# A change to a kernel

A Trainium2 kernel in raw Bass. Each change is traced through the code before it is run; then its result is given, and at the end why.

## The inputs

From the reference program:

~~~python
kernel_name = 'mk_adj_ffn_d2_adj_r2_7f5fae'
~~~

The reference program's inputs, by name, type and shape:

~~~text
x: float32 [4096, 128]
adj: float32 [4096, 4096]
L0_gnn_W: float32 [128, 128]
L0_gnn_B: float32 [128]
L0_ffn_W_ih: float32 [512, 128]
L0_ffn_W_hh: float32 [512, 128]
L0_ffn_b_ih: float32 [512]
L0_ffn_b_hh: float32 [512]
L0_ffn_W_lin: float32 [2, 128]
L0_ffn_b_lin: float32 [2]
L0_ffn_fw_att: float32 [1, 128]
L0_ffn_bw_att: float32 [1, 128]
L1_gnn_neigh_W: float32 [128, 128]
L1_gnn_lin_W: float32 [128, 256]
L1_ffn_ln1_w: float32 [128]
L1_ffn_ln2_w: float32 [128]
L1_ffn_wq: float32 [128, 128]
L1_ffn_wk: float32 [64, 128]
L1_ffn_wv: float32 [64, 128]
L1_ffn_wo: float32 [128, 128]
L1_ffn_router_w: float32 [8, 128]
L1_ffn_w1: float32 [8, 341, 128]
L1_ffn_w2: float32 [8, 128, 341]
L1_ffn_w3: float32 [8, 341, 128]
~~~

## The kernel

This version passes the check below. Parts that the changes do not touch are left out, as marked.

~~~python
import concourse.bass as bass
from concourse import mybir
from contextlib import ExitStack
import numpy as np
F32 = mybir.dt.float32
BF16 = mybir.dt.bfloat16
F16 = mybir.dt.float16
I32 = mybir.dt.int32
ACT = mybir.ActivationFunctionType
ALU = mybir.AluOpType
AX = mybir.AxisListType
RMAX = bass.bass_isa.ReduceOp.max
P = 128
N = 4096
NT = N // P
G = 512
NG = N // G
TPG = G // P
NHEAD, NKV, HD = 4, 2, 32
# ... lines 20 to 22 left out
VW = 3 * HD + 1
HCH = [(0, 128), (128, 128), (256, HID - 256)]
class Steps:
    def __init__(self, eng, sem, start=0):
        self.eng, self.sem, self.start, self.n = eng, sem, start, 0
# ... lines 28 to 35 left out
class Phase:
# ... lines 37 to 44 left out
    def sb(self, name, shape, dt=F32):
        return self.stack.enter_context(self.nc.sbuf_tensor(f"{self.name}_{name}", shape, dt))
    def ps(self, name, shape, dt=F32):
        return self.stack.enter_context(self.nc.psum_tensor(f"{self.name}_{name}", shape, dt))
    def sem(self, name):
        s = self.nc.alloc_semaphore(f"{self.name}_{name}")
        Phase.used.append(s)
        return s
# ... lines 53 to 86 left out
def normalise(nc, name, T, src, dst, dst_t, rms_weight=None, eps=1e-5, tiles=NT):
    with Phase(nc, name) as ph:
# ... lines 89 to 94 left out
        tp = [ph.ps(f"tp{i}", [P, G]) for i in range(2)]
# ... lines 96 to 153 left out
def project_rows(nc, name, src_t, weight, dst, bias=None):
    with Phase(nc, name) as ph:
        pp = [ph.ps(f"pp{i}", [P, TPG, P]) for i in range(2)]
# ... lines 157 to 183 left out
def neighbour_product(nc, T):
# ... lines 185 to 187 left out
    with Phase(nc, "gnn") as ph:
# ... lines 189 to 191 left out
        acc = [ph.ps(f"acc{i}", [P, G]) for i in range(2)]
        degs = ph.ps("degs", [P, NT])
# ... lines 194 to 257 left out
QUAD = 4
# ... lines 259 to 264 left out
def lstm(nc, T):
    NQ = NT * NT // QUAD
# ... lines 267 to 270 left out
    with Phase(nc, "lstm") as ph:
        wrec = ph.sb("wrec", [P, 2, 4, P], F16)
# ... lines 273 to 278 left out
        c_pair = ph.ps("c_pair", [P, 2])
        c_twice, tanh_c = c_pair[:, 0:1], c_pair[:, 1:2]
        warm = ph.sb("warm", [P, 1])
        h_parts = ph.sb("h_parts", [P, NH, 2], F16)
        gates = [ph.ps(f"gates{b}", [P, P, 3]) for b in range(2)]
        gate_o = [ph.ps(f"gate_o{b}", [P, P]) for b in range(2)]
        largest = ph.sb("largest", [P, 2])
# ... lines 286 to 304 left out
        acc = [ph.ps(f"acc{i}", [P, P]) for i in range(2)]
        tp = ph.ps("tp", [P, P])
# ... lines 307 to 317 left out
        def quad_at(v, period):
            q = v // PERIOD - period
            return q if 0 <= q < NQ else None
        @block.sync
        def _(sp):
            for q in range(NQ):
# ... lines 324 to 381 left out
        def _(act):
# ... lines 383 to 396 left out
            def shift(q, h):
                c = slice(h * HALF, (h + 1) * HALF)
# ... lines 399 to 404 left out
            def beside(v):
# ... lines 406 to 410 left out
                if q is not None and r in (6, 11):
                    h = 0 if r == 6 else 1
                    c = slice(h * HALF, (h + 1) * HALF)
# ... lines 414 to 418 left out
                if q is not None and r in (7, 12):
                    h = 0 if r == 7 else 1
                    c = slice(h * HALF, (h + 1) * HALF)
# ... lines 422 to 434 left out
        def _(dve):
# ... lines 436 to 438 left out
            for g, src in enumerate(GATES):
                cols = slice(src * P, (src + 1) * P)
# ... lines 441 to 445 left out
            nc.vector.tensor_reduce(largest[:, 0:1], wtmp[:, :, :], AX.XY, ALU.max,
                                    apply_absolute_value=True).then_inc(largest_ready, 1)
            dve.wait_ge(largest_of_all, 1)
            s.done(nc.vector.tensor_scalar(scale[:, 0:1].bitcast(I32), largest[:, 1:2].bitcast(I32), 0x7F800000, None,
# ... lines 450 to 480 left out
            def beside(v):
                r = v % PERIOD
                q = quad_at(v, 0)
                if q is not None and r < NPIECE:
                    c = slice(r * PIECE, min((r + 1) * PIECE, G)) if r != NPIECE - 1 else slice(r * PIECE, G)
# ... lines 486 to 490 left out
                if q is not None and NPIECE <= r < NPIECE + QUAD:
                    j = r - NPIECE
                    c = slice(j * P, (j + 1) * P)
# ... lines 494 to 541 left out
        def _(pool):
            pool.wait_ge(largest_ready, 1)
            nc.gpsimd.partition_all_reduce(largest[:, 1:2], largest[:, 0:1], P, RMAX).then_inc(largest_of_all, 1)
# ... lines 545 to 558 left out
def add_sequence_sums(nc, T):
    with Phase(nc, "sums") as ph:
        logit = [ph.ps(f"logit{i}", [P, 2, G]) for i in range(2)]
        back = [ph.ps(f"back{i}", [P, TPG, P]) for i in range(2)]
        wsel = ph.sb("wsel", [P, 2, P])
        one = [ph.sb(f"one{i}", [P, G]) for i in range(2)]
# ... lines 565 to 598 left out
        @block.scalar
        def _(act):
            act.wait_ge(ready, 1)
            for g in range(NG):
                act.wait_ge(logits_ready, g + 1)
                if g >= 2:
                    act.wait_ge(logit_used, g - 1)
                nc.scalar.activation(one[g % 2][:, :], logit[g % 2][:, 1, :], ACT.Identity,
                                     bias=blin[:, 1:2]).then_inc(one_ready, 1)
        @block.vector
        def _(dve):
            s = Steps(dve, chain)
            dve.wait_ge(loaded, 64)
            s.mark(nc.vector.memset(zero[:, :], 0.0))
            for l in range(2):
                s.mark(nc.vector.tensor_scalar(wsel[:, l, :], T.ones[:, :], wlin[:, l:l + 1], 0.5, ALU.mult, ALU.mult))
            s.mark(nc.vector.tensor_scalar(cols[:, 0:2], att[:, :], 0.5, None, ALU.mult))
            s.sync()
            s.mark(nc.vector.tensor_tensor(cols[:, 2:3], cols[:, 0:1], cols[:, 1:2], ALU.subtract))
            nc.vector.tensor_scalar(cols[:, 3:4], cols[:, 0:1], -1.0, None, ALU.mult).then_inc(ready, 1)
            for g in range(NG):
                c = slice(g * G, (g + 1) * G)
                dve.wait_ge(one_ready, g + 1)
                s.done(nc.vector.scalar_tensor_tensor(out=cls[:, :], in0=logit[g % 2][:, 0, :], scalar=blin[:, 0:1],
                                                      in1=one[g % 2][:, :], op0=ALU.add, op1=ALU.is_lt))
                nc.vector.tensor_tensor(w[:, c], cls[:, :], T.hid_t[:, c], ALU.mult).then_inc(logit_used, 1)
                dve.wait_ge(logit_used, g + 1)
                start = 0.0 if g == 0 else inc[:, g * G - 1:g * G]
                s.done(nc.vector.tensor_tensor_scan(out=inc[:, c], data0=w[:, c], data1=zero[:, :],
                                                    initial=start, op0=ALU.add, op1=ALU.add))
            s.done(nc.vector.tensor_tensor(cols[:, 4:5], inc[:, N - 1:N], cols[:, 1:2], ALU.mult))
            def add_back(g):
                dve.wait_ge(transposed, g + 1)
                o = T.x[:, TPG * g:TPG * (g + 1), :]
                nc.vector.tensor_tensor(o, o, back[g % 2][:, :, :], ALU.add).then_inc(added, 1)
            for g in range(NG):
                c = slice(g * G, (g + 1) * G)
                s.done(nc.vector.scalar_tensor_tensor(out=T.hid_t[:, c], in0=inc[:, c], scalar=cols[:, 2:3],
                                                      in1=T.hid_t[:, c], op0=ALU.mult, op1=ALU.add))
                s.done(nc.vector.scalar_tensor_tensor(out=T.hid_t[:, c], in0=w[:, c], scalar=cols[:, 3:4],
                                                      in1=T.hid_t[:, c], op0=ALU.mult, op1=ALU.add))
                nc.vector.tensor_scalar(T.hid_t[:, c], T.hid_t[:, c], cols[:, 4:5], None,
                                        ALU.add).then_inc(update_ready, 1)
                if g >= 1:
                    add_back(g - 1)
            add_back(NG - 1)
def combine_neighbours(nc, T):
    with Phase(nc, "combine") as ph:
        own = [ph.ps(f"own{i}", [P, TPG, P]) for i in range(2)]
        nb = [ph.ps(f"nb{i}", [P, TPG, P]) for i in range(2)]
        lin = ph.sb("lin", [P, 2, P])
        loaded, multiplied, scaled, added = (ph.sem(n) for n in ("loaded", "multiplied", "scaled", "added"))
        block = ph.block()
        @block.sync
        def _(sp):
            sp.dma_start(lin[:, :, :], T.D["lin_w"].rearrange("(a p) o -> p a o", p=P)).then_inc(loaded, 16)
        @block.tensor
        def _(pe):
            pe.wait_ge(loaded, 16)
            for g in range(NG):
                if g >= 2:
                    pe.wait_ge(added, g - 1)
                for k in range(TPG):
                    c = slice((TPG * g + k) * P, (TPG * g + k + 1) * P)
                    nc.tensor.matmul(own[g % 2][:, k, :], T.xn_t[:, c], lin[:, 0, :], start=True, stop=True)
                    last = nc.tensor.matmul(nb[g % 2][:, k, :], T.agg_t[:, c], lin[:, 1, :], start=True, stop=True)
                last.then_inc(multiplied, 1)
        @block.vector
        def _(dve):
            for g in range(NG):
                dve.wait_ge(multiplied, g + 1)
                for k in range(TPG):
                    t = TPG * g + k
                    last = nc.vector.scalar_tensor_tensor(out=T.x[:, t, :], in0=nb[g % 2][:, k, :],
                                                          scalar=T.deg[:, t:t + 1], in1=T.x[:, t, :],
                                                          op0=ALU.mult, op1=ALU.add)
                last.then_inc(scaled, 1)
                dve.wait_ge(scaled, g + 1)
                o = T.x[:, TPG * g:TPG * (g + 1), :]
                nc.vector.tensor_tensor(o, o, own[g % 2][:, :, :], ALU.add).then_inc(added, 1)
# ... lines 679 to 686 stand in the diff
        largest_of_all = ph.sb("largest_of_all", [P, 2])
        largest_ln = ph.sb("largest_ln", [P, 1])
        unscale = ph.sb("unscale", [P, 2])
        scale = ph.sb("scale", [P, 2])
# ... lines 691 to 702 stand in the diff
        tables = [ph.sem(f"tables{i}") for i in range(2)]
        q_projected, k_projected, v_ready = ph.sem("q_projected"), ph.sem("k_projected"), ph.sem("v_ready")
        q_turned_by, k_turned_by, v_stored = ph.sem("q_turned_by"), ph.sem("k_turned_by"), ph.sem("v_stored")
# ... lines 706 to 713 stand in the diff
        @block.sync
        def _(sp):
            sp.dma_start(raw[:, :], T.D["wqk"]).then_inc(w_loaded, 16)
            sp.dma_start(ln[:, :], T.D["ln1"].broadcast_to([P, P])).then_inc(ln_loaded, 16)
            sp.dma_start(wv[:, :], T.D["wv"]).then_inc(wv_loaded, 16)
            def load_tables(g):
                if g >= 2:
                    sp.wait_ge(q_turned_by, g - 1)
                    sp.wait_ge(k_turned_by, g - 1)
# ... lines 723 to 743 stand in the diff
                if g + 2 < NG:
# ... lines 745 to 751 stand in the diff
            pe.wait_ge(weights_ready, 2)
            for g in range(NG):
                x = T.xn_t[:, g * G:(g + 1) * G]
                if g >= 2:
                    pe.wait_ge(q_turned_by, g - 1)
                nc.tensor.matmul(q_plain[g % 2][:, :], wqk[:, 0:NQ], x, start=True, stop=True)
                nc.tensor.matmul(q_turned[g % 2][:, :], wqk[:, NQ:2 * NQ], x, start=True, stop=True).then_inc(q_projected, 1)
                if g >= 2:
                    pe.wait_ge(v_stored, g - 1)
                for t in range(TPG):
                    last = nc.tensor.matmul(vp[g % 2][:, t, :], T.xn_t[:, (TPG * g + t) * P:(TPG * g + t + 1) * P],
                                            wv[:, :], start=True, stop=True)
# ... lines 764 to 779 stand in the diff
            dve.wait_ge(all_ready, 1)
            s.sync()
            s.done(nc.vector.tensor_scalar(unscale[:, :], largest_of_all[:, :], largest_ln[:, :], 2.0 ** -40,
                                           ALU.mult, ALU.max))
            s.done(nc.vector.tensor_scalar(unscale[:, :].bitcast(I32), unscale[:, :].bitcast(I32), 0x7F800000, None,
                                           ALU.bitwise_and))
            s.mark(nc.vector.tensor_scalar(unscale[:, 0:1], unscale[:, 0:1], 2.0 ** -5, None, ALU.mult))
            s.mark(nc.vector.tensor_scalar(unscale[:, 1:2], unscale[:, 1:2], 2.0 ** -4, None, ALU.mult))
            s.sync()
            s.mark(nc.vector.reciprocal(scale[:, :], unscale[:, :]))
            s.mark(nc.vector.scalar_tensor_tensor(out=T.score_unit[:, :], in0=unscale[:, 0:1],
                                                  scalar=float(1.0 / np.sqrt(np.float32(HD))), in1=unscale[:, 1:2],
                                                  op0=ALU.mult, op1=ALU.mult))
            s.sync()
            nc.vector.tensor_scalar(wqk[:, 0:2 * NQ], raw[:, 0:2 * NQ], scale[:, 0:1], None,
                                    ALU.mult).then_inc(weights_ready, 1)
            nc.vector.tensor_scalar(wqk[:, 2 * NQ:], raw[:, 2 * NQ:], scale[:, 1:2], None,
                                    ALU.mult).then_inc(weights_ready, 1)
            def turn(g):
                b = g % 2
                dve.wait_ge(tables[b], 32 * (g // 2 + 1))
                dve.wait_ge(q_projected, g + 1)
                if g >= 2:
                    dve.wait_ge(q_low_ready, g - 1)
                    dve.wait_ge(q_high_ready, g - 1)
                    dve.wait_ge(q_ready, g - 1)
                nc.vector.tensor_tensor(q[b][:, :], q_plain[b][:, :], cos[b][:, :], ALU.mult)
                nc.vector.tensor_tensor(qs[b][:, :], q_turned[b][:, :], sin[b][:, :], ALU.mult).then_inc(q_turned_by, 1)
                dve.wait_ge(k_projected, g + 1)
                if g >= 2:
# ... lines 810 to 824 stand in the diff
                nc.vector.tensor_tensor(k_low[b][:, :], k[b][:, :], k_high[b][:, :], ALU.subtract).then_inc(k_low_ready, 1)
            for g in range(NG):
                turn(g)
                if g >= 1:
                    lows(g - 1)
# ... lines 830 to 854 stand in the diff
    with Phase(nc, "maxima") as ph:
        sc = [ph.ps(f"sc{i}", [P, 2, G]) for i in range(3)]
        flat = ph.ps("flat", [2, NHEAD, G], F16)
        part = ph.sb("part", [P, 2, NHEAD, NG // 2])
        neg = ph.sb("neg", [P, 2, NHEAD])
        halves = [ph.sb(f"halves{i}", [P, TPG, NHEAD, 2], F16) for i in range(2)]
        scored, reduced, neg_ready = ph.sem("scored"), ph.sem("reduced"), ph.sem("neg_ready")
        high_ready, halves_ready = ph.sem("high_ready"), ph.sem("halves_ready")
        flat_ready, placed, split = ph.sem("flat_ready"), ph.sem("placed"), ph.sem("split")
        block = ph.block()
        units = [(g, k, h, c) for g in range(NG) for k in range(TPG) for h in range(NHEAD) for c in range(g // 2 + 1)]
        tiles_done = [sum(NHEAD * (g // 2 + 1) * TPG for g in range(t // TPG)) + NHEAD * (t // TPG // 2 + 1) * (t % TPG + 1)
                      for t in range(NT)]
        @block.tensor
        def _(pe):
            def flatten(g):
                pe.wait_ge(halves_ready, TPG * (g + 1))
                if g >= 1:
                    pe.wait_ge(placed, g)
                for h in range(NHEAD):
                    for k in range(TPG):
                        last = nc.tensor.transpose(flat[:, h, k * P:(k + 1) * P], halves[g % 2][:, k, h, :],
                                                   T.ident16[:, :])
                last.then_inc(flat_ready, 1)
            for u, (g, k, h, c) in enumerate(units):
                if (k, h, c) == (1, 0, 0) and g >= 1:
                    flatten(g - 1)
                if u >= 3:
                    pe.wait_ge(reduced, u - 2)
                t = g * TPG + k
                for j in range(min(2, g + 1 - 2 * c)):
                    s = 2 * c + j
                    o = sc[u % 3][:, j, :]
                    last = nc.tensor.matmul(o, T.qs[h][0:K, t * P:(t + 1) * P], T.ks[h // 2][0:K, s * G:(s + 1) * G],
                                            start=True, stop=(s != g))
                    if s == g:
                        last = nc.tensor.matmul(o, T.ident16[:, :], T.future_keys[:, k, :], start=False, stop=True)
                last.then_inc(scored, 1)
            flatten(NG - 1)
        @block.vector
        def _(dve):
            for u, (g, k, h, c) in enumerate(units):
                w = min(2, g + 1 - 2 * c)
                t = g * TPG + k
                if h == 0 and c == 0 and t >= 2:
                    dve.wait_ge(neg_ready, t - 1)
                dve.wait_ge(scored, u + 1)
                nc.vector.reduce_max(part[:, k % 2, h, c:c + 1], sc[u % 3][:, 0:w, :].rearrange("p a s -> p (a s)"),
                                     AX.X).then_inc(reduced, 1)
                if h == NHEAD - 1 and c == g // 2:
                    dve.wait_ge(reduced, tiles_done[t])
                    if t >= 2:
                        dve.wait_ge(halves_ready, t - 1)
                    nc.vector.tensor_reduce(neg[:, k % 2, :], part[:, k % 2, :, 0:g // 2 + 1], AX.X, ALU.max,
                                            negate=True).then_inc(neg_ready, 1)
                    dve.wait_ge(neg_ready, t + 1)
                    if g >= 2:
                        dve.wait_ge(flat_ready, g - 1)
                    nc.vector.tensor_scalar(halves[g % 2][:, k, :, 0], neg[:, k % 2, :], 1 / MAX_UNIT, None,
                                            ALU.mult).then_inc(high_ready, 1)
                    dve.wait_ge(high_ready, t + 1)
                    nc.vector.scalar_tensor_tensor(out=halves[g % 2][:, k, :, 1], in0=neg[:, k % 2, :],
                                                   scalar=1 / MAX_UNIT, in1=halves[g % 2][:, k, :, 0],
                                                   op0=ALU.mult, op1=ALU.subtract).then_inc(halves_ready, 1)
        @block.gpsimd
        def _(pool):
            def part(i):
                return T.v_parts[:, :, :, i * HD:(i + 1) * HD]
            s = Steps(pool, split)
            s.done(nc.gpsimd.tensor_copy(part(0), T.v[:, :, :, :]))
            s.done(nc.gpsimd.tensor_tensor(T.v[:, :, :, :], T.v[:, :, :, :], part(0), ALU.subtract))
            s.done(nc.gpsimd.tensor_copy(part(1), T.v[:, :, :, :]))
            s.done(nc.gpsimd.tensor_tensor(part(2), T.v[:, :, :, :], part(1), ALU.subtract))
        @block.scalar
        def _(act):
            for g in range(NG):
                act.wait_ge(flat_ready, g + 1)
                for h in range(NHEAD):
                    last = nc.scalar.copy(T.qs[h][3 * HD:3 * HD + 2, g * G:(g + 1) * G], flat[:, h, :])
                last.then_inc(placed, 1)
def attend(nc, T):
    PROB_SHIFT = 8.0
    K = 3 * HD + 2
    NB = 4
    BEHIND = 4
    with Phase(nc, "attend") as ph:
        sc = [ph.ps(f"sc{i}", [P, 2, G]) for i in range(2)]
        heads = [ph.ps(f"heads{h}", [VW, G]) for h in range(NHEAD)]
        exp32 = [T.xn_t[:, i * 2 * G:(i + 1) * 2 * G].rearrange("p (k q) -> p k q", k=2) for i in range(NB)]
        high = [ph.sb(f"high{i}", [P, 2, G], F16) for i in range(NB)]
        low = [ph.sb(f"low{i}", [P, 2, G], F16) for i in range(NB)]
        ot = ph.sb("ot", [VW, NHEAD, G])
        wo = ph.sb("wo", [VW, NHEAD, P + 1])
        inv = ph.sb("inv", [P, 2, NHEAD])
# ... lines 949 to 954 left out
        units = [(g, 2 * pair, h) for g in range(NG) for pair in range(2 * (g + 1)) for h in range(NHEAD)]
        first_of = [units.index((g, 0, 0)) for g in range(NG)] + [len(units)]
        def queries(u):
            g, tile, h = units[u]
            return slice(2 * P if tile == TPG * g + 2 else 0, G)
# ... lines 960 to 965 left out
        def _(sp):
            sp.wait_ge(wo_zeroed, 1)
            for part in range(3):
                sp.dma_start(wo[part * HD:(part + 1) * HD, :, 0:P],
                             T.D["wo"].rearrange("(h d) o -> d h o", d=HD)).then_inc(loaded, 16)
        @block.tensor
        def _(pe):
            def score(u):
# ... lines 974 to 977 left out
                for k in range(2):
                    o = sc[u % 2][:, k, c]
                    last = nc.tensor.matmul(o, T.ks[h // 2][0:K, (tile + k) * P:(tile + k + 1) * P],
                                            T.qs[h][0:K, g * G + c.start:(g + 1) * G],
# ... lines 982 to 986 left out
            def multiply(u):
                g, tile, h = units[u]
                c = queries(u)
                if u == first_of[g] and g >= 1:
                    pe.wait_ge(heads_out, NHEAD * g)
                pe.wait_ge(low_ready, u + 1)
                for k in range(2):
                    values = T.v_parts[:, tile + k, h // 2, :]
                    for part in (high, low):
                        last = nc.tensor.matmul(heads[h][:, c], values, part[u % NB][:, k, c],
# ... lines 997 to 999 left out
            def project(g, k):
                if g * TPG + k >= 2:
                    pe.wait_ge(added, g * TPG + k - 1)
                for h in range(NHEAD):
# ... lines 1004 to 1008 left out
            for u in range(len(units)):
                for k in range(TPG):
                    g = after(u, BEHIND + 2 + k // 2 * 2)
                    if g is not None:
                        if k % 2 == 0:
                            pe.wait_ge(heads_out, NHEAD * (g + 1))
# ... lines 1015 to 1025 left out
            pe.wait_ge(heads_out, NHEAD * NG)
# ... lines 1027 to 1029 left out
        def _(act):
            unit = act.alloc_register("score_unit")
            act.reg_load(unit, T.score_unit[0:1, 0:1].bitcast(I32))
            def heads_away(g):
# ... lines 1034 to 1036 left out
                for h in range(NHEAD):
                    nc.scalar.copy(ot[:, h, :], heads[h][:, :]).then_inc(heads_out, 1)
# ... lines 1039 to 1061 left out
        def _(dve):
            def add_tile(g, k):
# ... lines 1064 to 1071 left out
                for h in range(NHEAD):
# ... lines 1073 to 1075 left out
                    if h < NHEAD - 1:
                        ins.then_inc(head_added, 1)
                        dve.wait_ge(head_added, (NHEAD - 1) * t + h + 1)
# ... lines 1079 to 1096 left out
def route(nc, T):
    with Phase(nc, "route") as ph:
# ... lines 1099 to 1108 left out
        high16 = ph.sb("high16", [P, NT, NE], F16)
        parts = ph.sb("parts", [P, NT, 2, NE])
        lp = ph.ps("lp", [P, NT, NE])
        back = [ph.ps(f"back{i}", [2 * NE, G]) for i in range(2)]
# ... lines 1113 to 1149 left out
        def _(dve):
# ... lines 1151 to 1155 left out
            s.mark(nc.vector.tensor_reduce(T.largest[:, 0:1], T.xn_t[:, 0:N], AX.X, ALU.max,
                                           apply_absolute_value=True))
            for j, (w, w_loaded) in enumerate(((T.w1, w1_loaded), (T.w3, w3_loaded))):
                dve.wait_ge(w_loaded, 16)
                s.mark(nc.vector.tensor_reduce(T.largest[:, 1 + j:2 + j], w[:, :, :], AX.XY, ALU.max,
# ... lines 1161 to 1163 left out
            s.done(nc.vector.tensor_reduce(neg[:, :], logits[:, :, :], AX.X, ALU.max, negate=True))
            nc.vector.tensor_tensor(logits[:, :, :], logits[:, :, :], wide(neg[:, :]), ALU.add).then_inc(less_max_ready, 1)
            dve.wait_ge(exps_ready, 1)
            s.done(nc.vector.tensor_reduce(s1[:, :], e[:, :, :], AX.X, ALU.add))
# ... lines 1168 to 1195 left out
def experts(nc, T, out):
    NC = len(HCH)
    FIRST_AND_OTHERS = (slice(0, 1), slice(1, NE))
    with Phase(nc, "experts") as ph:
        w13 = ph.sb("w13", [P, 2, 2, NE, HID], F16)
        f = [ph.sb(f"f{i}", [P, 2, G], F16) for i in range(2)]
        sel = ph.sb("sel", [P, NE, P], F16)
# ... lines 1203 to 1206 left out
        up = [[ph.ps(f"up{i}{j}", [P, G]) for j in range(2)] for i in range(2)]
        down = [ph.ps(f"down{i}", [P, G]) for i in range(2)]
        spread = ph.ps("spread", [P, G])
        back = ph.ps("back", [P, TPG, P])
# ... lines 1211 to 1363 left out
        def _(pool):
            lead(pool, total_ready)
            nc.gpsimd.partition_all_reduce(top[:, :], T.largest[:, :], P, RMAX).then_inc(top_ready, 1)
# ... lines 1367 to 1406 left out
def program(nc, D, out):
    T = Tensors()
    Phase.used.clear()
    with ExitStack() as ctx:
        def sb(name, shape, dt=F32):
            return ctx.enter_context(nc.sbuf_tensor(name, shape, dt))
        T.x = sb("x", [P, NT, P])
        T.xn = sb("xn", [P, NT, P])
        T.xn_t = sb("xn_t", [P, N + G])
        T.ident = sb("ident", [P, P])
        T.ones = sb("ones", [P, P])
        T.tiny = sb("tiny", [P, 1])
        T.D = D
        with ExitStack() as first:
            ctx_first = first.enter_context
            T.gnn_w = ctx_first(nc.sbuf_tensor("gnn_w", [P, P], F32))
            T.gnn_b = ctx_first(nc.sbuf_tensor("gnn_b", [P, P], F32))
            T.wih = ctx_first(nc.sbuf_tensor("wih", [P, 4 * P], F32))
            T.whh = ctx_first(nc.sbuf_tensor("whh", [P, 4 * P], F32))
            T.bias_rows = ctx_first(nc.sbuf_tensor("bias_rows", [P, 2, 4 * P], F32))
            T.msg = ctx_first(nc.sbuf_tensor("msg", [P, NT, P], F32))
            load_constants(nc, T, D)
            normalise(nc, "norm0", T, T.x, T.xn, T.xn_t)
            project_rows(nc, "message", T.xn_t, T.gnn_w, T.msg, T.gnn_b)
            T.hid_t = ctx_first(nc.sbuf_tensor("hid_t", [P, N], F32))
            lstm(nc, T)
            add_sequence_sums(nc, T)
        with ExitStack() as second:
            def sb2(name, shape, dt=F32):
                return second.enter_context(nc.sbuf_tensor(name, shape, dt))
            T.h = sb2("h", [P, NT, P])
            T.agg_t = sb2("agg_t", [P, N])
            T.deg = sb2("deg", [P, NT])
            T.neigh_w = sb2("neigh_w", [P, P])
            load(nc, "neigh", (T.neigh_w[:, :], D["neigh_w"]))
            normalise(nc, "norm2", T, T.x, T.xn, T.xn_t)
            project_rows(nc, "neigh", T.xn_t, T.neigh_w, T.h)
            neighbour_product(nc, T)
            combine_neighbours(nc, T)
        clear_semaphores(nc)
        normalise(nc, "norm3", T, T.x, T.xn, None)
        with ExitStack() as third:
            def sb3(name, shape, dt=F32):
                return third.enter_context(nc.sbuf_tensor(name, shape, dt))
            with ExitStack() as fourth:
                T.h1 = fourth.enter_context(nc.sbuf_tensor("h1", [P, NT, P], F32))
                T.ln_w = fourth.enter_context(nc.sbuf_tensor("ln_w", [P, P], F32))
                load(nc, "ln1", (T.ln_w[:, :], D["ln1"].broadcast_to([P, P])))
                normalise(nc, "rms1", T, T.xn, T.h1, T.xn_t, rms_weight=T.ln_w, eps=1e-6)
            T.qs = [sb3(f"qs{h}", [P, N], F16) for h in range(NHEAD)]
            T.ks = [sb3(f"ks{h}", [P, N], F16) for h in range(NKV)]
            T.score_unit = sb3("score_unit", [P, 1])
            T.v_parts = sb3("v_parts", [P, NT, NKV, VW], BF16)
            T.ident16 = sb3("ident16", [P, P], F16)
            T.past_queries = sb3("past_queries", [P, TPG, G], BF16)
            with ExitStack() as till_attend:
                T.v = till_attend.enter_context(nc.sbuf_tensor("v", [P, NT, NKV, HD], F32))
                split_heads(nc, T)
                T.future_keys = till_attend.enter_context(nc.sbuf_tensor("future_keys", [P, TPG, G], BF16))
                make_masks(nc, T)
                row_maxima(nc, T)
            attend(nc, T)
        with ExitStack() as fifth:
            T.route_t = fifth.enter_context(nc.sbuf_tensor("route_t", [P, N], F16))
            T.w1, T.w3 = (fifth.enter_context(nc.sbuf_tensor(n, [P, NE, HID], F32)) for n in ("w1", "w3"))
            T.w2 = fifth.enter_context(nc.sbuf_tensor("w2", [P, NE, len(HCH), P], F32))
            T.largest = fifth.enter_context(nc.sbuf_tensor("largest", [P, 3], F32))
            with ExitStack() as sixth:
                T.h2 = sixth.enter_context(nc.sbuf_tensor("h2", [P, NT, P], F32))
                T.ln_w = sixth.enter_context(nc.sbuf_tensor("ln_w2", [P, P], F32))
                load(nc, "ln2", (T.ln_w[:, :], D["ln2"].broadcast_to([P, P])))
                normalise(nc, "rms2", T, T.xn, T.h2, T.xn_t, rms_weight=T.ln_w, eps=1e-6)
            route(nc, T)
            experts(nc, T, out)
def rope_tables():
    inv = 1.0 / 10000.0 ** (np.arange(0, HD, 2, dtype=np.float32) / HD)
    freqs = np.outer(np.arange(N, dtype=np.float32), inv)
    emb = np.concatenate([freqs, freqs], axis=-1)
    cos, sin = np.cos(emb).T, np.sin(emb).T
    sign = np.where(np.arange(HD) < HD // 2, -1.0, 1.0).astype(np.float32)[:, None]
    return np.tile(cos, (P // HD, 1)), np.tile(sin * sign, (P // HD, 1))
def adjacency_blocks(adj):
    return np.ascontiguousarray(adj.reshape(NT, P, NT, P).transpose(0, 3, 2, 1)).reshape(NT, P, NT * P)
def layouts(inputs):
    a = {k: np.asarray(v) for k, v in inputs.items()}
    t = lambda w: np.ascontiguousarray(np.swapaxes(w, -1, -2))
    row = lambda w: np.ascontiguousarray(w.reshape(1, -1))
# ... lines 1494 to 1500 stand in the diff
        "b_ih": row(a["L0_ffn_b_ih"]), "b_hh": row(a["L0_ffn_b_hh"]),
        "neigh_w": t(a["L1_gnn_neigh_W"]), "lin_w": t(a["L1_gnn_lin_W"]),
        "w_lin": t(a["L0_ffn_W_lin"]), "b_lin": row(a["L0_ffn_b_lin"]),
        "fw_att": t(a["L0_ffn_fw_att"]), "bw_att": t(a["L0_ffn_bw_att"]),
        "ln1": row(a["L1_ffn_ln1_w"]), "ln2": row(a["L1_ffn_ln2_w"]),
        "wqk": t(wqk.reshape(-1, P)), "wv": t(a["L1_ffn_wv"]), "wo": t(a["L1_ffn_wo"]),
        "cos": cos, "sin": sin, "router_w": t(a["L1_ffn_router_w"]),
        "w1": t(a["L1_ffn_w1"]), "w2": t(a["L1_ffn_w2"]), "w3": t(a["L1_ffn_w3"]),
    }
def kernel(**inputs):
    import concourse.bacc as bacc
    from concourse.bass_utils import run_bass_kernel_spmd as run
    nc = bacc.Bacc("TRN2", target_bir_lowering=False, num_devices=1)
    arrays = layouts(inputs)
    D = {k: nc.dram_tensor(f"in_{k}", v.shape, mybir.dt.from_np(v.dtype), kind="ExternalInput").ap()
         for k, v in arrays.items()}
    out = nc.dram_tensor("out", [N, P], F32, kind="ExternalOutput").ap()
    program(nc, D, out)
    r = run(nc, [{f"in_{k}": v for k, v in arrays.items()}], core_ids=[0])
    return r.results[0]["out"]
~~~

## The check

Each version is built for the chip and then run in the instruction-level simulator with its race detector on. The run must end, and the outputs must be finite and agree with the reference within bounds. A version can fail by a data race, a semaphore race, a deadlock, NaN or inf, wrong values, a read of memory that it has not written, or a refusal by the build. The simulator fills memory that was never written with NaN and refuses most reads of bytes that still belong to an earlier tile.

## Change 1, to the kernel above

~~~diff
--- before.py
+++ after.py
@@ -679,8 +679,8 @@
 def split_heads(nc, T):
     NQ, NK = NHEAD * HD, NKV * HD
     with Phase(nc, "heads") as ph:
-        raw = ph.sb("raw", [P, 2 * NQ + 2 * NK])
-        wqk = ph.sb("wqk", [P, 2 * NQ + 2 * NK])
+        raw = ph.sb("raw", [P, 2 * NQ + 4 * NK])
+        wqk = ph.sb("wqk", [P, 2 * NQ + 4 * NK])
         wv = ph.sb("wv", [P, NK])
         ln = ph.sb("ln", [P, P])
         largest = ph.sb("largest", [P, 2])
@@ -691,12 +691,12 @@
         cos = [ph.sb(f"cos{i}", [P, G]) for i in range(2)]
         sin = [ph.sb(f"sin{i}", [P, G]) for i in range(2)]
         q, qs = ([ph.sb(f"{n}{i}", [P, G]) for i in range(2)] for n in ("q", "qs"))
-        k, ks = ([ph.sb(f"{n}{i}", [NK, G]) for i in range(2)] for n in ("k", "ks"))
+        k, ks = ([ph.sb(f"{n}{i}", [P, G]) for i in range(2)] for n in ("k", "ks"))
         q_high, q_low = ([ph.sb(f"{n}{i}", [P, G], F16) for i in range(2)] for n in ("q_high", "q_low"))
-        k_high, k_low = ([ph.sb(f"{n}{i}", [NK, G], F16) for i in range(2)] for n in ("k_high", "k_low"))
+        k_high, k_low = ([ph.sb(f"{n}{i}", [P, G], F16) for i in range(2)] for n in ("k_high", "k_low"))
         q_plain = [ph.ps(f"q_plain{i}", [P, G]) for i in range(2)]
         q_turned = [ph.ps(f"q_turned{i}", [P, G]) for i in range(2)]
-        k_plain, k_turned = ph.ps("k_plain", [NK, G]), ph.ps("k_turned", [NK, G])
+        k_plain, k_turned = ph.ps("k_plain", [P, G]), ph.ps("k_turned", [P, G])
         vp = [ph.ps(f"vp{i}", [P, TPG, NK]) for i in range(2)]
         w_loaded, ln_loaded, wv_loaded = ph.sem("w_loaded"), ph.sem("ln_loaded"), ph.sem("wv_loaded")
         chain, largest_ready, all_ready, weights_ready = (ph.sem(n) for n in ("chain", "largest_ready", "all_ready", "weights_ready"))
@@ -706,8 +706,9 @@
         q_ready, k_ready, ones_ready = ph.sem("q_ready"), ph.sem("k_ready"), ph.sem("ones_ready")
         q_high_ready, q_low_ready = ph.sem("q_high_ready"), ph.sem("q_low_ready")
         k_high_ready, k_low_ready = ph.sem("k_high_ready"), ph.sem("k_low_ready")
-        placed = [ph.sem(f"placed{i}") for i in range(2)]
-        PLACED = 16 * 3 * (NHEAD + NKV)
+        q_high_placed, q_low_placed, k_high_placed, k_low_placed = (
+            [ph.sem(f"{n}_placed{i}") for i in range(2)] for n in ("q_high", "q_low", "k_high", "k_low"))
+        ks_ready = ph.sem("ks_ready")
         block = ph.block()
         def rows(i):
             return slice(i * HD, (i + 1) * HD)
@@ -723,21 +724,11 @@
                 sp.dma_start(cos[g % 2][:, :], T.D["cos"][:, g * G:(g + 1) * G]).then_inc(tables[g % 2], 16)
                 sp.dma_start(sin[g % 2][:, :], T.D["sin"][:, g * G:(g + 1) * G]).then_inc(tables[g % 2], 16)
             def place(g):
-                c, done = slice(g * G, (g + 1) * G), placed[g % 2]
+                c = slice(g * G, (g + 1) * G)
                 sp.wait_ge(q_high_ready, g + 1)
                 for h in range(NHEAD):
-                    sp.dma_start(T.qs[h][rows(0), c], q_high[g % 2][rows(h), :]).then_inc(done, 16)
-                    sp.dma_start(T.qs[h][rows(2), c], q_high[g % 2][rows(h), :]).then_inc(done, 16)
-                sp.wait_ge(k_high_ready, g + 1)
-                for h in range(NKV):
-                    sp.dma_start(T.ks[h][rows(0), c], k_high[g % 2][rows(h), :]).then_inc(done, 16)
-                    sp.dma_start(T.ks[h][rows(1), c], k_high[g % 2][rows(h), :]).then_inc(done, 16)
-                sp.wait_ge(q_low_ready, g + 1)
-                for h in range(NHEAD):
-                    sp.dma_start(T.qs[h][rows(1), c], q_low[g % 2][rows(h), :]).then_inc(done, 16)
-                sp.wait_ge(k_low_ready, g + 1)
-                for h in range(NKV):
-                    sp.dma_start(T.ks[h][rows(2), c], k_low[g % 2][rows(h), :]).then_inc(done, 16)
+                    for i in (0, 2):
+                        sp.dma_start(T.qs[h][rows(i), c], q_high[g % 2][rows(h), :]).then_inc(q_high_placed[g % 2], 16)
             load_tables(0)
             load_tables(1)
             for g in range(NG):
@@ -745,7 +736,10 @@
                     load_tables(g + 2)
                 place(g)
             for i in range(2):
-                sp.wait_ge(placed[i], PLACED * (NG // 2))
+                sp.wait_ge(q_high_placed[i], 16 * 2 * NHEAD * (NG // 2))
+                sp.wait_ge(q_low_placed[i], 16 * NHEAD * (NG // 2))
+                sp.wait_ge(k_high_placed[i], 16 * NKV * (NG // 2))
+                sp.wait_ge(k_low_placed[i], 16 * NKV * (NG // 2))
         @block.tensor
         def _(pe):
             pe.wait_ge(wv_loaded, 16)
@@ -764,16 +758,14 @@
                 last.then_inc(v_ready, 1)
                 if g >= 1:
                     pe.wait_ge(k_turned_by, g)
-                nc.tensor.matmul(k_plain[:, :], wqk[:, 2 * NQ:2 * NQ + NK], x, start=True, stop=True)
-                nc.tensor.matmul(k_turned[:, :], wqk[:, 2 * NQ + NK:], x, start=True, stop=True).then_inc(k_projected, 1)
+                nc.tensor.matmul(k_plain[:, :], wqk[:, 2 * NQ:2 * NQ + 2 * NK], x, start=True, stop=True)
+                nc.tensor.matmul(k_turned[:, :], wqk[:, 2 * NQ + 2 * NK:], x, start=True, stop=True).then_inc(k_projected, 1)
         @block.vector
         def _(dve):
             s = Steps(dve, chain)
-            for h in range(NKV):
-                nc.vector.memset(T.ks[h][3 * HD:3 * HD + 2, :], MAX_UNIT)
             dve.wait_ge(w_loaded, 16)
             nc.vector.tensor_reduce(largest[:, 0:1], raw[:, 0:NQ], AX.X, ALU.max, apply_absolute_value=True)
-            nc.vector.tensor_reduce(largest[:, 1:2], raw[:, 2 * NQ:2 * NQ + NK], AX.X, ALU.max,
+            nc.vector.tensor_reduce(largest[:, 1:2], raw[:, 2 * NQ:2 * NQ + 2 * NK], AX.X, ALU.max,
                                     apply_absolute_value=True).then_inc(largest_ready, 1)
             dve.wait_ge(ln_loaded, 16)
             s.mark(nc.vector.tensor_reduce(largest_ln[:, :], ln[:, :], AX.X, ALU.max, apply_absolute_value=True))
@@ -810,15 +802,16 @@
                     dve.wait_ge(k_low_ready, g - 1)
                     dve.wait_ge(k_high_ready, g - 1)
                     dve.wait_ge(k_ready, g - 1)
-                nc.vector.tensor_tensor(k[b][:, :], k_plain[:, :], cos[b][0:NK, :], ALU.mult)
-                nc.vector.tensor_tensor(ks[b][:, :], k_turned[:, :], sin[b][0:NK, :], ALU.mult).then_inc(k_turned_by, 1)
+                nc.vector.tensor_tensor(k[b][:, :], k_plain[:, :], cos[b][:, :], ALU.mult)
+                nc.vector.tensor_tensor(ks[b][:, :], k_turned[:, :], sin[b][:, :], ALU.mult).then_inc(k_turned_by, 1)
             def lows(g):
                 b = g % 2
                 dve.wait_ge(v_ready, g + 1)
                 nc.vector.tensor_copy(T.v[:, TPG * g:TPG * (g + 1), :, :],
                                       vp[b][:, :, :].rearrange("p t (k d) -> p t k d", k=NKV)).then_inc(v_stored, 1)
                 if g >= 2:
-                    dve.wait_ge(placed[b], PLACED * (g // 2))
+                    dve.wait_ge(q_low_placed[b], 16 * NHEAD * (g // 2))
+                    dve.wait_ge(k_low_placed[b], 16 * NKV * (g // 2))
                 dve.wait_ge(q_high_ready, g + 1)
                 nc.vector.tensor_tensor(q_low[b][:, :], q[b][:, :], q_high[b][:, :], ALU.subtract).then_inc(q_low_ready, 1)
                 dve.wait_ge(k_high_ready, g + 1)
@@ -830,25 +823,49 @@
             lows(NG - 1)
         @block.gpsimd
         def _(pool):
+            for h in range(NKV):
+                nc.gpsimd.memset(T.ks[h][3 * HD:3 * HD + 2, :], MAX_UNIT).then_inc(ks_ready, 1)
+            pool.wait_ge(ks_ready, NKV)
             pool.wait_ge(largest_ready, 1)
             nc.gpsimd.partition_all_reduce(largest_of_all[:, :], largest[:, :], P, RMAX).then_inc(all_ready, 1)
             nc.gpsimd.memset(T.v_parts[:, :, :, VW - 1:VW], 1.0).then_inc(ones_ready, 1)
+            def place_low(g):
+                c = slice(g * G, (g + 1) * G)
+                pool.wait_ge(k_low_ready, g + 1)
+                for h in range(NKV):
+                    pool.dma_start(T.ks[h][rows(2), c], k_low[g % 2][rows(2 * h), :]).then_inc(k_low_placed[g % 2], 16)
             for g in range(NG):
                 b = g % 2
                 pool.wait_ge(q_turned_by, g + 1)
                 nc.gpsimd.tensor_tensor(q[b][:, :], q[b][:, :], qs[b][:, :], ALU.add).then_inc(q_ready, 1)
                 pool.wait_ge(k_turned_by, g + 1)
                 nc.gpsimd.tensor_tensor(k[b][:, :], k[b][:, :], ks[b][:, :], ALU.add).then_inc(k_ready, 1)
+                if g >= 1:
+                    place_low(g - 1)
+            place_low(NG - 1)
         @block.scalar
         def _(act):
+            def place_low(g):
+                c = slice(g * G, (g + 1) * G)
+                act.wait_ge(q_low_ready, g + 1)
+                for h in range(NHEAD):
+                    act.dma_start(T.qs[h][rows(1), c], q_low[g % 2][rows(h), :]).then_inc(q_low_placed[g % 2], 16)
             for g in range(NG):
                 b = g % 2
+                c = slice(g * G, (g + 1) * G)
                 if g >= 2:
-                    act.wait_ge(placed[b], PLACED * (g // 2))
+                    act.wait_ge(q_high_placed[b], 16 * 2 * NHEAD * (g // 2))
+                    act.wait_ge(k_high_placed[b], 16 * NKV * (g // 2))
                 act.wait_ge(q_ready, g + 1)
                 nc.scalar.copy(q_high[b][:, :], q[b][:, :]).then_inc(q_high_ready, 1)
                 act.wait_ge(k_ready, g + 1)
                 nc.scalar.copy(k_high[b][:, :], k[b][:, :]).then_inc(k_high_ready, 1)
+                act.wait_ge(k_high_ready, g + 1)
+                for h in range(NKV):
+                    act.dma_start(T.ks[h][0:2 * HD, c], k_high[b][2 * h * HD:2 * (h + 1) * HD, :]).then_inc(k_high_placed[b], 16)
+                if g >= 1:
+                    place_low(g - 1)
+            place_low(NG - 1)
 MAX_UNIT = 2.0 ** 15
 def row_maxima(nc, T):
     K = 3 * HD
@@ -1494,7 +1511,8 @@
     cos, sin = rope_tables()
     heads = np.concatenate([a["L1_ffn_wq"], a["L1_ffn_wk"]]).reshape(NHEAD + NKV, HD, P)
     swapped = np.concatenate([heads[:, HD // 2:], heads[:, :HD // 2]], axis=1)
-    wqk = np.concatenate([heads[:NHEAD], swapped[:NHEAD], heads[NHEAD:], swapped[NHEAD:]])
+    twice = lambda w: np.repeat(w, 2, axis=0)
+    wqk = np.concatenate([heads[:NHEAD], swapped[:NHEAD], twice(heads[NHEAD:]), twice(swapped[NHEAD:])])
     return {
         "x": a["x"], "adj": adjacency_blocks(a["adj"]), "gnn_w": a["L0_gnn_W"], "gnn_b": row(a["L0_gnn_B"]),
         "wih": t(a["L0_ffn_W_ih"]), "whh": t(a["L0_ffn_W_hh"]),
~~~

### Trace

1. Hunks in order.
- `raw` and `wqk` widen from 384 to 512 columns (`2 * NQ + 4 * NK`).
- `k`, `ks`, `k_high`, `k_low`, `k_plain` and `k_turned` go from 64 to 128 partitions.
- The semaphores `placed[2]` give way to four pairs, `q_high_placed`, `q_low_placed`, `k_high_placed` and `k_low_placed`, plus `ks_ready`.
- SP's `place` keeps only the eight q_high copies, and its final waits become four per parity.
- The K matmuls take 128 weight columns each.
- The `MAX_UNIT` memset leaves DVE for Pool, and `largest[:, 1:2]` reduces 128 columns.
- `turn` drops the `0:NK` slices, and `lows` waits on the low semaphores.
- Pool gains k_low copies. ACT gains q_low copies and a 64-row k_high copy.
- The host repeats each K head.

2. Shapes and layout. With NQ=128 and NK=64, the host array has 4+4+4+4 blocks of 32 rows, which is 512, so `T.D["wqk"]` is [128, 512] and equals `raw`. `np.repeat(w, 2, axis=0)` gives K0, K0, K1, K1. Columns 256:384 feed `k_plain` and 384:512 feed `k_turned`, with swapped heads in the same order. The K rows are therefore 0:32 K0, 32:64 K0, 64:96 K1, 96:128 K1. The copy `T.ks[h][0:2 * HD, c]` from `k_high[b][2 * h * HD:2 * (h + 1) * HD, :]` takes rows 0:64 for h=0 and 64:128 for h=1, which is the high half twice. Previously rows(0) and rows(1) both held the high half, so the result is the same. `k_low[g % 2][rows(2 * h), :]` is 0:32 or 64:96, into rows(2). The Q order high, low, high is kept. `cos` and `sin` are tiled four times over 128 partitions, so every K row gets its own head row. Duplicating columns does not alter a maximum. Nothing differs in value.

3. Space. A [128, 512] fp32 output is 2 KiB per partition, one PSUM bank, the same free extent as before. The count stays q_plain 2, q_turned 2, K 2, vp 2. In SBUF a tile of fewer partitions still reserves its bytes on all of them, so only `raw` and `wqk` grow, by 512 bytes each. The growth is small and no sum is needed. Semaphores grow by 7; the core has 256, of which some are reserved, and the unprinted phases prevent an exact total.

4. Operand legality. The K matmuls have 128 weight columns and 512 moving columns, one bank. DVE reads one PSUM and one SBUF input. Pool adds SBUF tiles only. The Pool memset starts at partition 96 on two partitions of fp16, and 2^15 fits fp16. The new DMAs leave from ACT and Pool, with fp16 on both sides, so there is no cast. Each partition row is a contiguous 512-element run.

5. Who writes the constant rows 96:98 of `T.ks`? Pool does: two memsets add 1 each to `ks_ready`, and `pool.wait_ge(ks_ready, NKV)` needs 2, so both must finish. The DMA writes cover rows 0:96 and never these. Pool then waits for `largest_ready`, which DVE raises without needing Pool. No cycle arises there.

6. Removed ordering: the old wait on `placed` covered the low copies, and these implied that DVE had read `q_high` and `k_high`. Can ACT now overwrite `q_high[0]` at g=2 while `lows(0)` still reads it? SP's q_high copies depend only on `q_high_ready`, so `q_high_placed` alone does not stop it. However, ACT at g=1 runs `place_low(0)`, whose `act.wait_ge(q_low_ready, 1)` is met by the subtraction in `lows(0)`. ACT's g=2 copy comes after this wait. At g=5 the same holds through `place_low(3)` in iteration 4.

7. The same question for `k_high[0]` at g=2 against the k_low subtraction of `lows(0)`. ACT never waits on `k_low_ready`. It does wait `k_ready` >= 3, raised by Pool's add after `k_turned_by` >= 3, raised in `turn(2)`, and that executes `dve.wait_ge(k_low_ready, g - 1)`, value 1, first. The chain closes through DVE and Pool semaphores. Pool's own `place_low(0)` at g=1 also waits `k_low_ready` >= 1.

8. DMA reads against rewrites.
- `q_high[b]`: 8 copies × 16 = 128 per trip. ACT waits 128*(g//2): 128 at g=2 and g=3, 384 at g=7.
- `k_high[b]`: 2×16 = 32 per trip; ACT waits 32 at g=2.
- `q_low[b]`: 4×16 = 64; `lows(2)` waits 64.
- `k_low[b]`: 32; `lows(2)` waits 32.

Can later increments fill an earlier count, as the Trainium skill's DMA page warns for two DMAs sharing a semaphore? For q_low parity 0, g=2's copies are issued only after `lows(2)`, which itself waited for the full 64, so every wait asks for all that has been issued on that semaphore. The same holds for q_high, since SP's place(2) needs `q_high_ready` >= 3, which follows ACT's wait. The k pairs follow suit. Each semaphore has one issuing engine, so increments do not mix across engines.

9. Are source tiles complete before each DMA? ACT issues k_high copies after `act.wait_ge(k_high_ready, g + 1)`, a wait on its own copy's completion. q_low copies follow `q_low_ready`, k_low copies follow `k_low_ready`, and q_high copies follow `q_high_ready`. Destination regions are disjoint by rows and by `c`.

10. Deadlock over in-order queues.
- g=0: DVE `turn(0)`; Pool adds; ACT copies and issues k_high; SP places.
- g=1: DVE `turn(1)`, which needs PE's second trip; PE waits `k_turned_by` 1, raised in turn(0). Pool adds, then blocks on `k_low_ready` 1. ACT copies, then blocks on `q_low_ready` 1. DVE enters `lows(0)`, which needs `v_ready` 1 and the high semaphores at 1, all already raised. Both unblock.
- g=3: `lows(2)` needs the placements of g=0, issued by ACT and Pool in iteration 1.
- g=7: `lows(6)` needs placements up to g=4, issued in iteration 5. The tail `lows(7)` needs those up to g=5, issued in iteration 6, and afterwards the tail `place_low(7)` calls run.

SP before place(g) loads tables g+2, waiting on turns of g only, so `turn(g+1)` never waits for a later placement. PE's `v_stored` g-1 comes from lows(g-2), which precedes `turn(g)`. No cycle.

11. Other reuses. `turn(2)` rewrites `q[0]` and `k[0]` after the low, high and ready waits, which cover DVE, ACT and Pool readers. K's PSUM pair is single, guarded by `pe.wait_ge(k_turned_by, g)`; the turned product follows the plain one on DVE, and completion there is in queue order.

12. Phase end. SP waits q_high 512, q_low 256, k_high 128, k_low 128 per parity: with four trips each of 128, 64, 32 and 32, these are the exact totals. Copies issued by ACT and Pool are thus landed before the next phase reads `T.qs` and `T.ks`.

13. Weighing. No fault was met. The riskiest new access is ACT's rewrite of `q_high` after the low placement left the combined semaphore. It is closed by `act.wait_ge(q_low_ready, g + 1)` in `place_low`, and for `k_high` by DVE's `k_low_ready` wait in `turn`. The remaining doubt is the unprinted semaphore total and the race detector's view of these chains. The forecast is a pass.

Verdict before the run: it passes the check (chance of passing: 88 in 100).

### Result

The version passed the check. It also gave the right result on a Trainium2 chip.

## Why change 1 passed

A near version failed with a data race:

~~~text
RaceCondition: Serialization hazard (Pool instruction with Q7 core 0 writing SBUF partitions 96-111 then Pool instruction with Q7 core 6 writing SBUF partitions 96-111): the earlier instruction is Pool instruction #396 and engine Pool is only synchronized with Pool instructions through #394 when the current instruction issues; two Q7 cores both reading, or both writing, the same 16 SBUF partitions at the same time can corrupt data and hang the Pool engine (seen on trn2 hardware). Make the Pool engine wait for the earlier instruction's completion before it issues the current one.
Earlier instruction:
[cut]
~~~

From that version to this one:

~~~diff
--- before.py
+++ after.py
@@ -826,4 +826,5 @@
             for h in range(NKV):
                 nc.gpsimd.memset(T.ks[h][3 * HD:3 * HD + 2, :], MAX_UNIT).then_inc(ks_ready, 1)
+            pool.wait_ge(ks_ready, NKV)
             pool.wait_ge(largest_ready, 1)
             nc.gpsimd.partition_all_reduce(largest_of_all[:, :], largest[:, :], P, RMAX).then_inc(all_ready, 1)
~~~

The easiest place to break is the move of the `MAX_UNIT` memset from DVE to Pool. `T.ks[h][3 * HD:3 * HD + 2, :]` starts at partition 96. In a Pool compute instruction the Q7 cores are counted from the operand's start partition, so core 0 writes there. `partition_all_reduce` on `largest_of_all[:, :]` starts at partition 0, so its core 6 has partitions 96-111.

The Trainium skill's GPSIMD page says consecutive Pool instructions are not a barrier between the cores. The message gives the rule that decides the case: two cores writing the same 16 partitions at once can corrupt data and hang the engine, unless Pool waits for the earlier instruction's completion. That the two tensors lie at different bytes does not help.

The near version lacked only `pool.wait_ge(ks_ready, NKV)`. Its message names core 0 then core 6 on partitions 96-111, with Pool synchronised through #394 and not #396. The earlier instruction is a `ks` memset, since the wait on the memsets' increments is all that differs; the later one is likely the all-reduce, the next Pool instruction. The wait for both increments (NKV = 2) orders them. `pool.wait_ge(largest_ready, 1)` cannot, since DVE raises it without Pool. The two memsets share one start, so the same core serves both. Before the change DVE did this memset, so no Pool core pair arose. The chip gave the right result with the wait; no chip run without it is shown.

The trace in hindsight. Partly a lucky pass: the core-map hazard was not seen. Step 5 quoted `pool.wait_ge(ks_ready, NKV)` and correctly found that both memsets must finish, but tested only who writes the rows and whether a cycle arises. Step 4 noted the start at partition 96 and stopped there.

Step 6 is false in "SP's q_high copies depend only on `q_high_ready`": for g + 2 < NG, SP also passes `load_tables(g + 2)` first, with `q_turned_by` and `k_turned_by` at g + 1. Its conclusion stands, closed by `q_low_ready`. Step 13 names that rewrite the riskiest access; the near run points to the memset.

The counts in steps 3, 8, 10 and 12 recompute. The pass settles the semaphore total left open in steps 3 and 13.

To carry over. When an instruction moves to Pool and its operand starts at another partition than its Pool neighbour's, count the Q7 cores from each start, and check for a completion wait between them where different cores touch the same 16 partitions.
